# A change to a kernel

A Trainium2 kernel in raw Bass. Each change is traced through the code before it is run; then its result is given, and at the end why.

## The inputs

From the reference program:

~~~python
kernel_name = 'mk_vit_tower_postln_d2_tok_img1024_r4_964632'
~~~

The reference program's inputs, by name, type and shape:

~~~text
x: float32 [4, 512, 256, 4]
L0_tok_W0: float32 [512, 256]
L0_tok_W1: float32 [512, 256]
L0_tok_Wo: float32 [256, 512]
L0_attn_Wq: float32 [256, 256]
L0_attn_bq: float32 [256]
L0_attn_Wk: float32 [256, 256]
L0_attn_bk: float32 [256]
L0_attn_Wv: float32 [256, 256]
L0_attn_bv: float32 [256]
L0_attn_Wo: float32 [256, 256]
L0_attn_bo: float32 [256]
L0_ffn_w_gate: float32 [1024, 256]
L0_ffn_w_up: float32 [1024, 256]
L0_ffn_w_down: float32 [256, 1024]
L1_attn_Wq: float32 [256, 256]
L1_attn_bq: float32 [256]
L1_attn_Wk: float32 [256, 256]
L1_attn_bk: float32 [256]
L1_attn_Wv: float32 [256, 256]
L1_attn_bv: float32 [256]
L1_attn_Wo: float32 [256, 256]
L1_attn_bo: float32 [256]
L1_ffn_wg: float32 [256, 8]
L1_ffn_fc1_w: float32 [8, 1024, 256]
L1_ffn_fc1_b: float32 [8, 1024]
L1_ffn_fc2_w: float32 [8, 1024, 256]
L1_ffn_fc2_b: float32 [8, 256]
L1_ffn_ln_gamma: float32 [256]
L1_ffn_ln_beta: float32 [256]
~~~

## The kernel

This version passes the check below. Parts that the changes do not touch are left out, as marked.

~~~python
from contextlib import ExitStack
import concourse.bass as bass
import numpy as np
from concourse import mybir
F32 = mybir.dt.float32
BF16 = mybir.dt.bfloat16
U32 = mybir.dt.uint32
ALU = mybir.AluOpType
ACT = mybir.ActivationFunctionType
AX = mybir.AxisListType
P = 128
B, S, D = 4, 512, 256
N = B * S
KD = D // P
NT = S // P
NTT = N // P
DE = 512
ME = DE // P
H, DH = 16, 16
SLOT = 32
HG = P // SLOT
NG = H // HG
HB = P // DH
NB = H // HB
Q_PARTS = (0, 0, 1, 0, 2, 1)
K_PARTS = (0, 1, 0, 2, 0, 1)
KS = len(Q_PARTS) * DH
KM = KS + 3
HALF_WINDOW = 64
I0 = 1024
MI = I0 // P
E, HE = 8, 1024
MH = HE // P
CAP = 2 * int(1.25 * ((N + E - 1) // E))
CT = CAP // P
ROWS = E * CAP
HC = CAP // 2
EPS_LN = 1e-5
EPS_Q = 1e-5
EPS_GATE = 1.1920929e-07
MAGIC = 1.5 * 2.0 ** 23
MASKED = -1.0e30
C_ID, C_TRI, C_ONE, C_REV, C_IDX, C_END = 0, 128, 256, 384, 512, 640
M_CAUSAL, M_WINDOW, M_END = 0, S, S + 2 * P
WINDOW, CAUSAL = 0, 1
LAG, TURN = 5, 2
def q_range(kind, kt):
    if kind == CAUSAL:
        return kt * P, S
    return max(0, kt * P - HALF_WINDOW), min(S, (kt + 1) * P + HALF_WINDOW)
def k_range(kind, t):
    if kind == CAUSAL:
        return 0, (t + 1) * P
    return max(0, t * P - HALF_WINDOW), min(S, (t + 1) * P + HALF_WINDOW)
def build(nc, xT, w01, wtok, wattn, wo, battn, brow, wq0, wdn, wgate, consts, masks, w1, w2, b1, b2, lnrow, out):
    disp = nc.dram_tensor("dispatched_rows", (ROWS, D), F32, kind="Internal").ap()
    ydram = nc.dram_tensor("expert_rows", (ROWS + P, D), F32, kind="Internal").ap()
    ctx = ExitStack()
    with ctx:
        def sb(name, shape, dt=F32):
            return ctx.enter_context(nc.sbuf_tensor(name, shape, dt))
        def sem(name):
            return ctx.enter_context(nc.semaphore(name))
        cst = sb("cst", [P, C_END])
# ... lines 65 to 74 left out
        qdn = sb("qdn", [P, MI, D], BF16)
        gatew = sb("gatew", [P, KD, E])
        h3 = sb("h3", [P, NTT, D])
        logits = sb("logits", [P, NTT, E])
        x_sb = sb("x_sb", [P, KD, S])
        h = sb("h", [P, NT, D])
        res = sb("res", [P, NT, D])
        hT = sb("hT", [P, KD, S])
        att = sb("att", [P, NT, D])
        attT = sb("attT", [P, KD, S])
        lnx = att
        stat = sb("stat", [P, 4, 6])
        mv = sb("mv", [P, NTT, 2])
        rstd = sb("rstd", [P, NTT, 2])
        small = sb("small", [P, 32])
        wsc = sb("wsc", [P, 16])
        neg_half = sb("neg_half", [P, 4])
        ident = cst[:, C_ID:C_ID + P]
        ones = cst[:, C_ONE:C_ONE + P]
        ps = ctx.enter_context(nc.psum_tensor("ps", [P, 8, 512], F32))
        def bank(i):
            return ps[:, i, :]
        for_x, for_tok, for_attn, for_ffn, for_cst = (sem(n) for n in (
            "for_x", "for_tok", "for_attn", "for_ffn", "for_cst"))
        prep = sem("prep")
        prep_act = sem("prep_act")
        prep_pe = sem("prep_pe")
        prep_pool = sem("prep_pool")
        zeroed = sem("zeroed")
        routed = sem("routed")
        route_pe = sem("route_pe")
        route_act = sem("route_act")
        dve_route = sem("dve_route")
        scattered = sem("scattered")
        gathered = sem("gathered")
        pos_first = sem("pos_first")
        stored = sem("stored")
        wa_in = sem("wa_in")
        go = [sem(f"go{i}") for i in range(3)]
        arrived = sem("arrived")
        bs = {n: sem(n) for n in (
            "gu_mm", "relu_done", "hid_done", "h0_mm", "h0_done",
            "hT_mm0", "hT_done0", "hT_mm1", "hT_done1", "hT_mm2", "hT_done2",
            "fq_done", "fq_mm", "fqT_done", "fgu_mm", "fsq_done", "fh_done", "fq2_done", "fq2_mm", "fq2T_done",
            "fdn_mm", "lg_mm", "lg_done", "x_in", "keep_done", "dve_chain", "act_chain", "pool_chain")}
        for l in range(2):
            for n in ("qk_mm", "ev_done", "p1_done", "rest_done", "p2_done", "part_done", "stack_in0", "stack_in1",
                      "nmax_in0", "nmax_in1", "nparts_done", "nrow_done", "v_mm", "v_done", "s_mm", "max_done", "nm_mm",
                      "st_mm", "exp_done", "sel_done", "pv_mm", "ot_done", "ob_mm", "o_done", "oT_mm", "oT_done",
                      "pr_mm", "res_done"):
                bs[f"{n}{l}"] = sem(f"{n}{l}")
        for l in range(3):
            for n in ("lns_done", "var_done", "rstd_done", "ln_done"):
                bs[f"{n}{l}"] = sem(f"{n}{l}")
        batch_range = range(arrived.num, max(s.num for s in bs.values()) + 1)
        assert len(batch_range) == len(bs) + 1
        e_arrived = sem("e_arrived")
        es = {n: sem(n) for n in ("wb_in", "xT_mm", "xT_done", "f1_mm", "silu_done", "f2_mm", "y_done", "y_out",
                                  "wa_next")}
        expert_range = range(e_arrived.num, max(s.num for s in es.values()) + 1)
        assert len(expert_range) == len(es) + 1
        c_arrived = sem("c_arrived")
        cs = {n: sem(n) for n in ("mix_done", "hb_done", "n1_done", "pos_done", "cvar_done", "crstd_done", "cn_done", "out_done", "c_chain",
                                  "fin_done")}
        combine_range = range(c_arrived.num, max(s.num for s in cs.values()) + 1)
        assert len(combine_range) == len(cs) + 1
        def turn_ends(eng, gate, turn, counter, clear=None):
            if clear is not None:
                eng.wait_ge(counter, 4)
                eng.sem_clear(clear)
                eng.sem_inc(gate, 1)
            else:
                eng.sem_inc(counter, 1)
                eng.wait_ge(gate, turn + 1)
        with ExitStack() as c2:
            def sb2(name, shape, dt=F32):
                return c2.enter_context(nc.sbuf_tensor(name, shape, dt))
            relu_g = att[:, :, :].rearrange("p (a t) d -> p a (t d)", a=2)
            hid = sb2("hid", [P, ME, S])
            qs = sb2("qs", [P, H, S], BF16)
            ks = sb2("ks", [P, H, S], BF16)
            proj = sb2("proj", [P, 2, S])
            parts = sb2("parts", [P, 2 * NB, 3, S], BF16)
            vaug = sb2("vaug", [P, NT, H * SLOT])
            nmax = sb2("nmax", [P, 2, HG, NT])
            nrest = sb2("nrest", [P, HG, NT])
            nparts = sb2("nparts", [P, 2, NT, 3 * HG], BF16)
            nrows = sb2("nrows", [3 * HG, 2, S], BF16)
            junk = sb2("junk", [P, 2, S], BF16)
            probs = sb2("probs", [P, 3, HG, S])
            oT = sb2("oT", [P, NG, S])
            rsum = sb2("rsum", [P, NT, H])
            fq = sb2("fq", [P, D])
            fqb = sb2("fqb", [P, 2, D], BF16)
            fqT = sb2("fqT", [P, 2, KD, P], BF16)
            fr = hid[:, 0:2, :].rearrange("p a n -> p (a n)")
            fsq = hid[:, 2:4, :].rearrange("p a n -> p (a n)")
            fh = sb2("fh", [P, I0])
            fq2 = sb2("fq2", [P, I0], BF16)
            fq2T = sb2("fq2T", [P, MI, P], BF16)
            zero_rows = h3[:, NTT - 2:NTT, :]
            wgu_f = [v[:, :, :].rearrange("p g s -> p (g s)").bitcast(F32)[:, 0:KD * I0] for v in (qs, ks)]
            wdn_f = oT[:, :, :].rearrange("p g s -> p (g s)")
            with nc.Block() as block:
                @block.sync
                def _(sp):
                    for n in range(2):
                        sp.dma_start(wgu_f[n], wq0[n]).then_inc(for_ffn, 16)
                    sp.dma_start(wdn_f, wdn).then_inc(for_ffn, 16)
                    for k in range(KD):
                        sp.dma_start(tokw[:, k, :], w01[:, k, :]).then_inc(for_tok, 16)
                        sp.dma_start(x_sb[:, k, :], xT[0, k * P:(k + 1) * P, 0:S]).then_inc(for_x, 16)
                    sp.dma_start(tokwo[:, :, :], wtok).then_inc(for_tok, 16)
                    sp.wait_ge(prep_pool, 1)
                    for c in range(ROWS // (2 * P)):
                        sp.dma_start(disp[c * 2 * P:(c + 1) * 2 * P, :].rearrange("(p r) d -> p r d", r=2),
                                     zero_rows).then_inc(zeroed, 16)
                    sp.dma_start(ydram[ROWS:ROWS + P, :], zero_rows[:, 0, :]).then_inc(zeroed, 16)
                    def stack(l):
                        for blk in range(NB):
                            for part, ready in enumerate(("p1_done", "p2_done", "part_done")):
                                for is_k in range(2):
                                    i = 2 * blk + is_k
                                    sp.wait_ge(bs[f"{ready}{l}"], i + 1)
                                    dst, order = (ks, K_PARTS) if is_k else (qs, Q_PARTS)
                                    for r in range(len(order)):
                                        if order[r] == part:
                                            sp.dma_start(dst[r * DH:(r + 1) * DH, blk * HB:(blk + 1) * HB, :],
                                                         parts[:, i, part, :]).then_inc(bs[f"stack_in{blk}{l}"], 16)
                        for g in range(NG):
                            sp.wait_ge(bs[f"nrow_done{l}"], g + 1)
                            sp.dma_start(qs[KS:KM, g * HG:(g + 1) * HG, :], nrows[:, g % 2, :]
                                         ).then_inc(bs[f"nmax_in{g % 2}{l}"], 16)
                    with sp.Fori(0, B) as b:
                        sp.wait_ge(bs["gu_mm"], ME)
                        sp.dma_start(x_sb[:, :, :], xT[0, :, bass.ds((b + 1) % B * S, S)].rearrange(
                            "(k p) n -> p k n", p=P)).then_inc(bs["x_in"], 16)
                        stack(0)
                        stack(1)
                        sp.wait_ge(bs["x_in"], 16)
                        turn_ends(sp, go[0], b, arrived, clear=batch_range)
                @block.gpsimd
                def _(pool):
                    pool.memset(zero_rows[:, :, :], 0.0).then_inc(prep_pool, 1)
                    pool.memset(neg_half[:, :], -0.5)
                    pool.memset(vaug[:, :, :], 0.0).then_inc(prep_pool, 1)
                    pool.wait_ge(prep_pool, 2)
                    pool.memset(vaug[:, :, :].rearrange("p t (h s) -> p (t h) s", s=SLOT)[:, :, DH:DH + 1],
                                1.0).then_inc(prep_pool, 1)
                    def second_parts(l):
                        for i in range(2 * NB):
                            pool.wait_ge(bs[f"rest_done{l}"], i + 1)
                            pool.tensor_copy(parts[:, i, 1, :], proj[:, i % 2, :]).then_inc(bs[f"p2_done{l}"], 1)
                    def residual(l, ready, count):
                        for t in range(NT):
                            if ready is not None:
                                pool.wait_ge(bs[ready], count + t)
                            pool.tensor_tensor(res[:, t, :], h[:, t, :], ar[l][:, D:2 * D],
                                               ALU.add).then_inc(bs[f"res_done{l}"], 1)
                    def select(kind, l):
                        for u in range(NG * NT):
                            kt = u % NT
                            lo, hi = q_range(kind, kt)
                            pool.wait_ge(bs[f"exp_done{l}"], 2 * u + 2)
                            cuts = []
                            if kind == CAUSAL:
                                cuts.append((0, P, 0, 1, -1))
                            else:
                                cut = kt * P + HALF_WINDOW - lo
                                cuts.append((0, cut, lo - kt * P + HALF_WINDOW, 1, -1))
                                cuts.append((cut, hi - lo, 0, -1, 1))
                            for i, (a, z, base, step, mult) in enumerate(cuts):
                                part = probs[:, u % 3, :, a:z]
                                ins = pool.affine_select(out=part, in_=part, compare_op=ALU.is_ge, fill=0.0,
                                                         base=base, pattern=[[0, HG], [step, z - a]],
                                                         channel_multiplier=mult)
                            ins.then_inc(bs[f"sel_done{l}"], 1)
                    def rstds(n, rows):
                        for t in range(rows):
                            pool.wait_ge(bs[f"var_done{n}"], t + 1)
                            pool.tensor_tensor(rstd[:, t, 0:1], mv[:, t, 1:2], neg_half[:, 0:1],
                                               ALU.pow).then_inc(bs[f"rstd_done{n}"], 1)
                    with pool.Fori(0, B) as b:
                        pool.wait_ge(for_attn, 16 * 8)
                        second_parts(0)
                        residual(0, "h0_done", 1)
                        select(WINDOW, 0)
                        rstds(0, NT)
                        rstds(1, NT)
                        second_parts(1)
                        residual(1, "ln_done1", 1)
                        select(CAUSAL, 1)
                        rstds(2, NT)
                        pool.wait_ge(zeroed, 16 * (ROWS // (2 * P) + 1))
                        for t in range(NT):
                            pool.wait_ge(bs["ln_done2"], t + 1)
                            pool.tensor_copy(h3[:, bass.ds(b * NT + t, 1), :], h[:, t:t + 1, :]
                                             ).then_inc(bs["keep_done"], 1)
                        pool.wait_ge(bs["keep_done"], NT)
                        turn_ends(pool, go[0], b, arrived)
                @block.scalar
                def _(act):
                    act.dma_start(cst[:, :], consts).then_inc(for_cst, 16)
                    act.dma_start(fh[:, 0:M_END], masks).then_inc(for_cst, 16)
                    for l in range(2):
                        act.dma_start(aw[l][:, :, :], wattn[l]).then_inc(for_attn, 16)
                        act.dma_start(awo[l][:, :, :], wo[l]).then_inc(for_attn, 16)
                        act.dma_start(ab[l][:, :], battn[l]).then_inc(for_attn, 16)
                        act.dma_start(ar[l][:, :], brow[l]).then_inc(for_attn, 16)
                    act.dma_start(gatew[:, :, :], wgate).then_inc(for_cst, 16)
                    def turned(n, l):
                        for t in range(NT):
                            act.wait_ge(bs[f"hT_mm{n}"], t + 1)
                            act.activation(hT[:, :, t * P:(t + 1) * P],
                                           bank(6 + t % 2)[:, 0:KD * P].rearrange("p (k n) -> p k n", k=KD),
                                           ACT.Copy).then_inc(bs[f"hT_done{n}"], 1)
                    def attention(kind, l):
                        for i in range(2 * NB):
                            act.wait_ge(bs[f"qk_mm{l}"], i + 1)
                            if i >= 2:
                                act.wait_ge(bs[f"part_done{l}"], i - 1)
                            kw = dict(bias=ab[l][:, i:i + 1], scale=1.0 if i % 2 else DH ** -0.5)
                            act.activation(proj[:, i % 2, :], bank(i % 4), ACT.Identity,
                                           **kw).then_inc(bs[f"ev_done{l}"], 1)
                            act.activation(parts[:, i, 0, :], bank(i % 4), ACT.Identity,
                                           **kw).then_inc(bs[f"p1_done{l}"], 1)
                        def maxima_rows(g):
                            act.wait_ge(bs[f"nm_mm{l}"], g + 1)
                            if g >= 2:
                                act.wait_ge(bs[f"nmax_in{g % 2}{l}"], 16 * (g // 2))
                            act.activation(nrows[:, g % 2, :], bank(7).bitcast(BF16)[0:3 * HG, 0:S],
                                           ACT.Copy).then_inc(bs[f"nrow_done{l}"], 1)
                        for u in range(NG * NT):
                            g, kt = divmod(u, NT)
                            lo, hi = q_range(kind, kt)
                            if u == 0:
                                maxima_rows(0)
                            if u >= 3:
                                act.wait_ge(bs[f"pv_mm{l}"], u - 2)
                            for half in range(2):
                                v = 2 * u + half
                                pair = 2 * (1 - half)
                                if (v + LAG - TURN) % (2 * NT) == 0 and v < 2 * NT * (NG - 1):
                                    maxima_rows((v + LAG - TURN) // (2 * NT))
                                act.wait_ge(bs[f"st_mm{l}"], v + 1)
                                act.activation(probs[:, u % 3, pair:pair + 2, 0:hi - lo],
                                               ps[:, 2 * (v % 2):2 * (v % 2) + 2, 0:hi - lo],
                                               ACT.Exp).then_inc(bs[f"exp_done{l}"], 1)
                            if kt == 1 and g:
                                act.wait_ge(bs[f"pv_mm{l}"], NT * g)
                                act.activation(oT[:, g - 1, :], bank(6), ACT.Copy).then_inc(bs[f"ot_done{l}"], 1)
                        act.wait_ge(bs[f"pv_mm{l}"], NT * NG)
                        act.activation(oT[:, NG - 1, :], bank(6), ACT.Copy).then_inc(bs[f"ot_done{l}"], 1)
                        for t in range(NT):
                            act.wait_ge(bs[f"oT_mm{l}"], t + 1)
                            act.activation(attT[:, :, t * P:(t + 1) * P],
                                           bank(6 + t % 2)[:, 0:KD * P].rearrange("p (k n) -> p k n", k=KD),
                                           ACT.Copy).then_inc(bs[f"oT_done{l}"], 1)
                    with act.Fori(0, B) as b:
                        for m in range(ME):
                            act.wait_ge(bs["gu_mm"], m + 1)
                            if m >= 2:
                                act.wait_ge(bs["hid_done"], m - 1)
                            act.activation(relu_g[:, m % 2, :], bank(2 * (m % 2)),
                                           ACT.Relu).then_inc(bs["relu_done"], 1)
                        turned(0, 0)
                        act.wait_ge(for_attn, 16 * 8)
                        attention(WINDOW, 0)
                        def gate_squares(t):
                            act.wait_ge(bs["fq_mm"], t + 1)
                            if t >= 2:
                                act.wait_ge(bs["fgu_mm"], t - 1)
                            act.activation(fqT[:, t % 2, :, :],
                                           bank(6 + t % 2).bitcast(BF16)[:, 0:KD * P].rearrange(
                                               "p (k n) -> p k n", k=KD), ACT.Copy).then_inc(bs["fqT_done"], 1)
                            act.wait_ge(bs["fgu_mm"], t + 1)
                            act.activation(hid[:, 0:2, :], ps[:, 0:2, :],
                                           ACT.Relu).then_inc(bs["act_chain"], 1)
                            act.wait_ge(bs["act_chain"], t + 1)
                            if t:
                                act.wait_ge(bs["fh_done"], t)
                            act.activation(fsq, fr, ACT.Square).then_inc(bs["fsq_done"], 1)
                        gate_squares(0)
                        for t in range(NT):
                            if t + 1 < NT:
                                gate_squares(t + 1)
                            act.wait_ge(bs["fq2_mm"], t + 1)
                            if t:
                                act.wait_ge(bs["fdn_mm"], t)
# ... lines 364 to 372 left out
                def _(pe):
# ... lines 374 to 384 left out
                    def attention(kind, l, hT_ready):
# ... lines 386 to 405 left out
                        def scores(g, t, pair):
# ... lines 407 to 410 left out
                            for j in (pair, pair + 1):
# ... lines 412 to 414 left out
                                hd = g * HG + j
                                mm(bank(4 + j % 2)[:, 0:hi - lo], qs[0:KS, hd, t * P:(t + 1) * P],
                                   ks[0:KS, hd, lo:hi], start=True, stop=True).then_inc(bs[f"s_mm{l}"], 1)
                        def maxima(g):
                            pe.wait_ge(bs[f"nparts_done{l}"], g + 1)
# ... lines 420 to 425 left out
                        def scores_T(g, kt, half):
# ... lines 427 to 434 left out
                            for i in range(2):
                                j = pair + i
                                hd = g * HG + j
                                ins = mm(bank(2 * (v % 2) + i)[:, 0:hi - lo], ks[0:KM, hd, kt * P:(kt + 1) * P],
                                         qs[0:KM, hd, lo:hi], start=True, stop=True)
                            ins.then_inc(bs[f"st_mm{l}"], 1)
                        def values(g, kt):
# ... lines 442 to 479 left out
                        def heads_turn(t):
                            pe.wait_ge(bs[f"o_done{l}"], t + 1)
                            if t >= 2:
                                pe.wait_ge(bs[f"oT_done{l}"], t - 1)
                            for k in range(KD):
                                ins = pe.transpose(bank(6 + t % 2)[:, k * P:(k + 1) * P],
                                                   att[:, t, k * P:(k + 1) * P], ident)
                            ins.then_inc(bs[f"oT_mm{l}"], 1)
                        def project(t):
                            pe.wait_ge(bs[f"oT_done{l}"], t + 1)
                            if t >= 2:
                                pe.wait_ge(bs[f"lns_done{2 * l}"], t - 1)
                            for k in range(KD):
                                ins = mm(bank(t % 2)[:, 0:D], attT[:, k, t * P:(t + 1) * P], awo[l][:, k, :],
                                         start=(k == 0), stop=(k == KD - 1))
                            ins.then_inc(bs[f"pr_mm{l}"], 1)
                        for s in range(NT + 2):
                            if s < NT:
                                heads_back(s)
                            if 1 <= s < NT + 1:
                                heads_turn(s - 1)
                            if s >= 2:
                                project(s - 2)
                    pe.wait_ge(prep, 1)
                    mm(bank(7)[:, 0:4], ones, wsc[:, 0:4], start=True, stop=True).then_inc(prep_pe, 1)
                    pe.wait_ge(for_x, 16 * 2)
                    pe.wait_ge(for_tok, 16 * 3)
                    pe.wait_ge(for_cst, 16 * 3)
                    pe.wait_ge(prep_pool, 3)
                    pe.wait_ge(prep, 2)
                    with pe.Fori(0, B) as b:
                        for m in range(ME):
                            if m >= 2:
                                pe.wait_ge(bs["hid_done"], m - 1)
                            for n in range(2):
                                c = n * DE + m * P
                                for k in range(KD):
                                    ins = mm(bank(2 * (m % 2) + n), tokw[:, k, c:c + P], x_sb[:, k, :],
                                             start=(k == 0), stop=(k == KD - 1))
                            ins.then_inc(bs["gu_mm"], 1)
                        turn0 = turn(0, "h0_done")
                        pe.wait_ge(bs["hid_done"], ME)
                        for t in range(NT + 1):
                            if t < NT:
                                if t >= 2:
                                    pe.wait_ge(bs["h0_done"], t - 1)
                                for m in range(ME):
                                    ins = mm(bank(4 + t % 2)[:, 0:D], hid[:, m, t * P:(t + 1) * P], tokwo[:, m, :],
                                             start=(m == 0), stop=(m == ME - 1))
                                ins.then_inc(bs["h0_mm"], 1)
                            if t:
                                turn0(t - 1)
                        pe.wait_ge(for_attn, 16 * 8)
                        attention(WINDOW, 0, "hT_done0")
                        def f_turn(t):
                            pe.wait_ge(bs["fq_done"], t + 1)
                            if t >= 2:
                                pe.wait_ge(bs["fqT_done"], t - 1)
                            for k in range(KD):
                                ins = pe.transpose(bank(6 + t % 2).bitcast(BF16)[:, k * P:(k + 1) * P],
                                                   fqb[:, t % 2, k * P:(k + 1) * P], identb[:, :])
                            ins.then_inc(bs["fq_mm"], 1)
                        def f_up(t):
                            pe.wait_ge(bs["fqT_done"], t + 1)
                            if t:
                                pe.wait_ge(bs["fh_done"], t)
                            else:
                                pe.wait_ge(bs["lns_done0"], NT)
                            for n in range(4):
                                for k in range(KD):
                                    ins = mm(bank(n), fqT[:, t % 2, k, :], qgu[:, k, n * 512:(n + 1) * 512],
                                             start=(k == 0), stop=(k == KD - 1))
                            ins.then_inc(bs["fgu_mm"], 1)
                        def f_turn2(t):
                            pe.wait_ge(bs["fq2_done"], t + 1)
# ... lines 555 to 576 left out
                            f_down(t)
                        for t in range(NT):
                            turn1(t)
                        attention(CAUSAL, 1, "hT_done1")
                        turn2 = turn(2, "ln_done2")
                        for t in range(NT):
                            turn2(t)
                        pe.wait_ge(bs["hT_done2"], NT)
                        for t in range(NT):
                            for k in range(KD):
                                ins = mm(bank(4)[:, t * E:(t + 1) * E], hT[:, k, t * P:(t + 1) * P], gatew[:, k, :],
                                         start=(k == 0), stop=(k == KD - 1))
                        ins.then_inc(bs["lg_mm"], 1)
                        pe.wait_ge(bs["lg_mm"], 1)
                        turn_ends(pe, go[0], b, arrived)
                @block.vector
                def _(dve):
                    done = [0]
                    def link(ins):
                        done[0] += 1
                        ins.then_inc(bs["dve_chain"], 1)
                        dve.wait_ge(bs["dve_chain"], done[0])
                    dve.wait_ge(for_ffn, 16 * 3)
                    dve.wait_ge(for_cst, 48)
                    dve.wait_ge(prep_pool, 3)
                    link(dve.memset(wsc[:, :], 0.0))
                    ws = (wgu_f[0], wgu_f[1], wdn_f)
                    for n, w in enumerate(ws):
                        ins = dve.tensor_reduce(wsc[:, n:n + 1], w, AX.X, ALU.add, apply_absolute_value=True)
                    ins.then_inc(prep, 1)
                    dve.tensor_copy(identb[:, :], ident)
                    dve.tensor_copy(maskb[:, :], fh[:, 0:M_END])
                    dve.tensor_copy(trib[:, :], cst[:, C_TRI:C_TRI + 2 * P])
                    dve.wait_ge(prep_pe, 1)
                    link(dve.tensor_scalar(wsc[:, 4:8], bank(7)[:, 0:4], 1.0 / (I0 * D), EPS_Q, ALU.mult, ALU.max))
                    link(dve.reciprocal(wsc[:, 8:12], wsc[:, 4:8]))
                    for n, w in enumerate(ws):
                        q = qgu[:, :, n * I0:(n + 1) * I0] if n < 2 else qdn[:, :, :]
                        link(dve.tensor_scalar(w, w, wsc[:, 8 + n:9 + n], MAGIC, ALU.mult, ALU.add))
                        link(dve.tensor_scalar(w, w, MAGIC + 1.0, MAGIC - 1.0, ALU.min, ALU.max))
                        link(dve.tensor_scalar(q, w.rearrange("p (k n) -> p k n", k=q.shape[1]), MAGIC, None,
                                               ALU.subtract))
                    link(dve.tensor_tensor(wsc[:, 12:13], wsc[:, 4:5], wsc[:, 4:5], ALU.mult))
                    link(dve.tensor_tensor(wsc[:, 12:13], wsc[:, 12:13], wsc[:, 5:6], ALU.mult))
                    link(dve.tensor_scalar(wsc[:, 13:14], wsc[:, 6:7], 1.0 / 127.0, None, ALU.mult))
                    dve.wait_ge(for_attn, 16 * 8)
                    for l in range(2):
                        ab_q = ab[l][:, :].rearrange("p (b c) -> p b c", c=2)[:, :, 0:1]
                        link(dve.tensor_scalar(ab_q, ab_q, DH ** -0.5, None, ALU.mult))
                    link(dve.memset(ks[KS:KM, :, :], 1.0))
                    dve.nop().then_inc(prep, 1)
                    dve.sem_clear(bs["dve_chain"])
                    done[0] = 0
                    def ln_sum(n, t, psum, res_in, scale=None):
                        o = lnx[:, t, :]
                        if scale is None:
                            ins = dve.tensor_tensor(o, psum, res_in, ALU.add)
                        else:
                            ins = dve.scalar_tensor_tensor(o, psum, scale, res_in, ALU.mult, ALU.add)
                        ins.then_inc(bs[f"lns_done{n}"], 1)
                        dve.wait_ge(bs[f"lns_done{n}"], t + 1)
                        link(dve.bn_stats(stat[:, t % 2, :], o))
                        link(dve.bn_aggr(mv[:, t, :], stat[:, t % 2, :]))
                        dve.tensor_scalar(mv[:, t, 1:2], mv[:, t, 1:2], EPS_LN, None,
                                          ALU.add).then_inc(bs[f"var_done{n}"], 1)
                    def ln_out(n, t):
                        dve.wait_ge(bs[f"rstd_done{n}"], t + 1)
                        dve.tensor_scalar(h[:, t, :], lnx[:, t, :], mv[:, t, 0:1], rstd[:, t, 0:1], ALU.subtract,
                                          ALU.mult).then_inc(bs[f"ln_done{n}"], 1)
                    def attention(kind, l):
                        def remainders(blk):
                            for i in range(2 * blk, 2 * blk + 2):
# ... lines 649 to 706 left out
                    def quant(t):
                        c = small[:, 8 * (t % 4):8 * (t % 4) + 8]
                        dve.wait_ge(bs["ln_done0"], t + 1)
                        link(dve.tensor_reduce(c[:, 0:1], h[:, t, :], AX.X, ALU.max, apply_absolute_value=True))
                        link(dve.tensor_scalar(c[:, 0:1], c[:, 0:1], EPS_Q, 1.0 / 127.0, ALU.max, ALU.mult))
                        link(dve.reciprocal(c[:, 1:2], c[:, 0:1]))
                        link(dve.tensor_scalar(fq[:, :], h[:, t, :], c[:, 1:2], MAGIC, ALU.mult, ALU.add))
                        if t >= 2:
                            dve.wait_ge(bs["fq_mm"], t - 1)
                        dve.tensor_scalar(fqb[:, t % 2, :], fq[:, :], MAGIC, 127.0, ALU.subtract,
                                          ALU.min).then_inc(bs["fq_done"], 1)
                        link(dve.tensor_tensor(c[:, 2:3], c[:, 0:1], c[:, 0:1], ALU.mult))
                        link(dve.tensor_tensor(c[:, 2:3], c[:, 2:3], c[:, 0:1], ALU.mult))
                        link(dve.tensor_tensor(c[:, 2:3], c[:, 2:3], wsc[:, 12:13], ALU.mult))
# ... lines 721 to 725 left out
                                          ALU.mult).then_inc(bs["fh_done"], 1)
                        dve.wait_ge(bs["fh_done"], t + 1)
                        link(dve.tensor_reduce(c[:, 3:4], fh[:, :], AX.X, ALU.max, apply_absolute_value=True))
                        link(dve.tensor_tensor(c[:, 3:4], c[:, 3:4], c[:, 2:3], ALU.mult))
                        link(dve.tensor_scalar(c[:, 3:4], c[:, 3:4], EPS_Q, None, ALU.max))
                        link(dve.reciprocal(c[:, 4:5], c[:, 3:4]))
                        link(dve.tensor_tensor(c[:, 4:5], c[:, 4:5], c[:, 2:3], ALU.mult))
                        link(dve.tensor_scalar(c[:, 4:5], c[:, 4:5], 127.0, None, ALU.mult))
                        link(dve.tensor_tensor(c[:, 5:6], c[:, 3:4], wsc[:, 13:14], ALU.mult))
                        link(dve.tensor_scalar(fh[:, :], fh[:, :], c[:, 4:5], MAGIC, ALU.mult, ALU.add))
                        if t:
                            dve.wait_ge(bs["fq2_mm"], t)
                        dve.tensor_scalar(fq2[:, :], fh[:, :], MAGIC, 127.0, ALU.subtract,
                                          ALU.min).then_inc(bs["fq2_done"], 1)
                    with dve.Fori(0, B) as b:
                        for m in range(ME):
                            dve.wait_ge(bs["relu_done"], m + 1)
                            dve.tensor_tensor(hid[:, m, :], bank(2 * (m % 2) + 1), relu_g[:, m % 2, :],
                                              ALU.mult).then_inc(bs["hid_done"], 1)
                        for t in range(NT):
                            dve.wait_ge(bs["h0_mm"], t + 1)
                            dve.tensor_copy(h[:, t, :], bank(4 + t % 2)[:, 0:D]).then_inc(bs["h0_done"], 1)
                        dve.wait_ge(for_attn, 16 * 8)
                        attention(WINDOW, 0)
                        quant(0)
                        quant(1)
                        hidden(0)
                        for t in range(NT):
                            if t + 2 < NT:
                                quant(t + 2)
                            if t + 1 < NT:
                                hidden(t + 1)
                            dve.wait_ge(bs["fdn_mm"], t + 1)
                            ln_sum(1, t, bank(5)[:, 0:D], h[:, t, :], scale=small[:, 8 * t + 5:8 * t + 6])
                            ln_out(1, t)
                        attention(CAUSAL, 1)
                        dve.wait_ge(bs["lg_mm"], 1)
                        dve.tensor_copy(logits[:, bass.ds(b * NT, NT), :],
                                        bank(4)[:, 0:NT * E].rearrange("p (t e) -> p t e", e=E)
                                        ).then_inc(bs["lg_done"], 1)
                        dve.wait_ge(bs["lg_done"], 1)
                        turn_ends(dve, go[0], b, arrived)
                        done[0] = 0
        with ExitStack() as c3:
            def sb3(name, shape, dt=F32):
                return c3.enter_context(nc.sbuf_tensor(name, shape, dt))
            R = {n: sb3(f"r_{n}", [P, NTT, E]) for n in ("e", "p", "q", "m0", "m1", "t0")}
# ... lines 773 to 794 left out
            with nc.Block() as block:
                def load_weights(eng, e, s, sem_):
                    eng.dma_start(w1s[:, s, :, :], w1[bass.ds(e, 1), :, :, :].rearrange("o p k n -> p (o k) n")
                                  ).then_inc(sem_, 16)
                    eng.dma_start(w2s[:, s, :, :], w2[bass.ds(e, 1), :, :, :].rearrange("o p k n -> p (o k) n")
                                  ).then_inc(sem_, 16)
                    eng.dma_start(b2s[:, s, :], b2[bass.ds(e, 1), :, :].rearrange("o p n -> p (o n)")
                                  ).then_inc(sem_, 16)
                def load_rows(eng, e, s, sem_):
                    eng.dma_start(dx[:, s, :, :], dx_v[bass.ds(e, 1), :, :, :].rearrange("o p t d -> p (o t) d")
                                  ).then_inc(sem_, 16)
                @block.sync
                def _(sp):
                    sp.dma_start(b1s[:, :, :], b1).then_inc(wa_in, 16)
                    sp.dma_start(lnr[:, :], lnrow).then_inc(wa_in, 16)
                    load_weights(sp, 0, 0, wa_in)
                    sp.wait_ge(scattered, 16 * 2 * NTT)
                    load_rows(sp, 0, 0, wa_in)
                    with sp.Fori(0, E // 2) as i:
                        load_weights(sp, i * 2 + 1, 1, es["wb_in"])
                        load_rows(sp, i * 2 + 1, 1, es["wb_in"])
                        nxt = (i * 2 + 2) % E
                        sp.wait_ge(es["f2_mm"], CT)
                        sp.wait_ge(es["y_done"], CT)
                        load_weights(sp, nxt, 0, es["wa_next"])
                        load_rows(sp, nxt, 0, es["wa_next"])
                        for j in range(2):
                            sp.wait_ge(es["y_done"], CT * (j + 1))
                            sp.dma_start(y_v[bass.ds(i * 2 + j, 1), :, :, :].rearrange("o p t d -> p (o t) d"),
                                         ysb[:, :, :]).then_inc(es["y_out"], 16)
                        sp.wait_ge(es["y_out"], 32)
                        sp.wait_ge(es["wa_next"], 64)
                        turn_ends(sp, go[1], i, e_arrived, clear=expert_range)
                @block.gpsimd
                def _(pool):
                    pool.wait_ge(routed, 1)
                    for t in range(NTT):
                        for k in range(2):
                            pool.indirect_dma_start(
                                out=disp, out_offset=bass.IndirectOffsetOnAxis(ap=posu[:, k, t:t + 1], axis=0),
                                in_=h3[:, t, :], in_offset=None, bounds_check=ROWS - 1,
                                oob_is_err=False).then_inc(scattered, 16)
                    with pool.Fori(0, E // 2) as i:
                        turn_ends(pool, go[1], i, e_arrived)
# ... lines 839 to 887 left out
                def _(act):
                    act.wait_ge(route_act, 1)
                    act.activation(R["e"][:, :, :], R["t0"][:, :, :], ACT.Exp).then_inc(route_act, 1)
                    act.wait_ge(wa_in, 16 * 6)
                    with act.Fori(0, E // 2) as i:
                        for s in range(2):
                            for m in range(MH):
                                n = s * MH + m
                                act.wait_ge(es["f1_mm"], n + 1)
                                if m == 0 and s:
                                    act.wait_ge(es["f2_mm"], CT)
                                act.activation(hTe[:, m, :].rearrange("p (a n) -> p a n", a=2),
                                               ps[:, 2 * (n % 2):2 * (n % 2) + 2, 0:HC], ACT.Silu,
                                               bias=b1s[:, bass.ds(i * 2 + s, 1), m:m + 1].rearrange(
                                                   "p a b -> p (a b)")).then_inc(es["silu_done"], 1)
                        act.wait_ge(es["silu_done"], 2 * MH)
                        turn_ends(act, go[1], i, e_arrived)
                @block.vector
                def _(dve):
                    done = [0]
                    def link(ins):
                        done[0] += 1
                        ins.then_inc(dve_route, 1)
                        dve.wait_ge(dve_route, done[0])
                    def bc(v):
                        return v.rearrange("p (t o) -> p t o", o=1).to_broadcast([P, NTT, E])
# ... lines 914 to 923 left out
                    for k in range(2):
# ... lines 925 to 934 left out
                        if k == 0:
                            link(dve.tensor_scalar(R["t0"][:, :, :], m[:, :, :], -4.0, None, ALU.mult))
                            link(dve.tensor_tensor(R["q"][:, :, :], cur[:, :, :], R["t0"][:, :, :], ALU.add))
                            cur = R["q"]
                    dve.nop().then_inc(route_pe, 1)
                    link(dve.tensor_tensor(rc[:, 5, :], rc[:, 3, :], rc[:, 4, :], ALU.add))
                    link(dve.tensor_scalar(rc[:, 5, :], rc[:, 5, :], EPS_GATE, None, ALU.max))
# ... lines 942 to 1007 left out
                def _(sp):
                    with sp.Fori(0, B) as b:
                        sp.wait_ge(cs["fin_done"], NT)
                        sp.dma_start(outv[bass.ds(b, 1), :, :, :].rearrange("o p t d -> p (o t) d"),
                                     n2).then_inc(cs["out_done"], 16)
                        sp.wait_ge(cs["out_done"], 16)
                        turn_ends(sp, go[2], b, c_arrived, clear=combine_range)
                @block.gpsimd
                def _(pool):
                    def gather(t):
                        for k in range(2):
                            pool.indirect_dma_start(
                                out=y_at[k][:, t, :], out_offset=None, in_=ydram,
                                in_offset=bass.IndirectOffsetOnAxis(ap=pos_turn[:, k, t:t + 1], axis=0)
                            ).then_inc(gathered, 16)
                    pool.tensor_copy(pos_turn[:, :, :], posu[:, :, 0:NT]).then_inc(pos_first, 1)
                    pool.wait_ge(pos_first, 1)
                    for t in range(NT):
                        gather(t)
                    with pool.Fori(0, B) as b:
                        pool.wait_ge(gathered, (b + 1) * (16 * 2 * NT))
                        pool.tensor_copy(pos_turn[:, :, :], posu[:, :, bass.ds((b + 1) % B * NT, NT)]
                                         ).then_inc(cs["pos_done"], 1)
                        for t in range(NT):
                            pool.tensor_tensor(hb[:, t:t + 1, :], h3[:, bass.ds(b * NT + t, 1), :],
                                               lnr[:, D:2 * D].rearrange("p (o d) -> p o d", o=1),
                                               ALU.add).then_inc(cs["hb_done"], 1)
                        for t in range(2 * NT):
                            if t < NT:
                                if t == 0:
                                    pool.wait_ge(cs["pos_done"], 1)
                                pool.wait_ge(cs["mix_done"], NT + t + 1)
                                gather(t)
                            pool.wait_ge(cs["cvar_done"], t + 1)
                            pool.tensor_tensor(rstd[:, t, 0:1], mv[:, t, 1:2], neg_half[:, 0:1],
                                               ALU.pow).then_inc(cs["crstd_done"], 1)
                        pool.wait_ge(cs["crstd_done"], 2 * NT)
                        turn_ends(pool, go[2], b, c_arrived)
                    pool.wait_ge(gathered, 16 * 2 * (NTT + NT))
                @block.scalar
                def _(act):
                    with act.Fori(0, B) as b:
                        turn_ends(act, go[2], b, c_arrived)
                @block.tensor
                def _(pe):
                    with pe.Fori(0, B) as b:
                        turn_ends(pe, go[2], b, c_arrived)
# ... lines 1055 to 1057 left out
                    def link(ins):
                        done[0] += 1
                        ins.then_inc(cs["c_chain"], 1)
                        dve.wait_ge(cs["c_chain"], done[0])
                    def moments(n, x):
                        link(dve.bn_stats(stat[:, n % 2, :], x))
                        link(dve.bn_aggr(mv[:, n, :], stat[:, n % 2, :]))
                        dve.tensor_scalar(mv[:, n, 1:2], mv[:, n, 1:2], EPS_LN, None,
                                          ALU.add).then_inc(cs["cvar_done"], 1)
                    with dve.Fori(0, B) as b:
                        def tile(v, t):
                            return v[:, bass.ds(b * NT + t, 1), :].rearrange("p o d -> p (o d)")
# ... lines 1070 to 1098 left out
def kernel(**inputs):
# ... lines 1100 to 1102 left out
    def rows(w):
        return w.reshape(-1, P, w.shape[1]).transpose(1, 0, 2)
    def wide(*vs):
        return np.broadcast_to(np.concatenate(vs)[None], (P, sum(v.size for v in vs)))
    def by_dim(w):
        return w.reshape(-1, NB, HB, DH).swapaxes(2, 3).reshape(w.shape)
# ... lines 1109 to 1128 left out
    ins = {
# ... lines 1130 to 1132 left out
        "wattn": np.stack(wattn), "wo": np.stack(wo), "battn": np.stack(battn), "brow": np.stack(brow),
        "wq0": np.stack([rows(a["L0_ffn_w_gate"].T).reshape(P, -1), rows(a["L0_ffn_w_up"].T).reshape(P, -1)]),
        "wdn": rows(a["L0_ffn_w_down"].T).reshape(P, -1),
        "wgate": rows(a["L1_ffn_wg"]),
        "consts": consts, "masks": masks,
        "w1": a["L1_ffn_fc1_w"].transpose(0, 2, 1).reshape(E, KD, P, HE).transpose(0, 2, 1, 3),
# ... lines 1139 to 1145 left out
    aps = [nc.dram_tensor(n, v.shape, mybir.dt.from_np(v.dtype), kind="ExternalInput").ap() for n, v in ins.items()]
    out = nc.dram_tensor("out", (B, S, D), F32, kind="ExternalOutput").ap()
# ... lines 1148 to 1150 left out
~~~

## The check

Each version is built for the chip and then run in the instruction-level simulator with its race detector on. The run must end, and the outputs must be finite and agree with the reference within bounds. A version can fail by a data race, a semaphore race, a deadlock, NaN or inf, wrong values, a read of memory that it has not written, or a refusal by the build. The simulator fills memory that was never written with NaN and refuses most reads of bytes that still belong to an earlier tile. The race detector takes semaphore waits and drains, with what follows from them, as order. Queue order serves between TensorE's matmuls and transposes, except in the row-tile case below; on another engine it does not order a compute instruction's write after an earlier compute instruction's read, whatever the distance. It also counts as data races, when nothing orders them, two engines on one PSUM bank and 32-partition quadrant, reads included; two matmuls from different row tiles of one tiling mode into one bank and quadrant; and two Pool instructions in which different Q7 cores both read or both write the same 16 partitions, the cores being counted from each operand's start partition. A wait on an engine's compute instruction covers its earlier compute instructions. Most reads of SBUF or PSUM bytes last written under another tensor's name are refused, padding included.

## Change 1, to the kernel above

~~~diff
--- before.py
+++ after.py
@@ -94,8 +94,9 @@
         ps = ctx.enter_context(nc.psum_tensor("ps", [P, 8, 512], F32))
         def bank(i):
             return ps[:, i, :]
-        for_x, for_tok, for_attn, for_ffn, for_cst = (sem(n) for n in (
-            "for_x", "for_tok", "for_attn", "for_ffn", "for_cst"))
+        for_x, for_tok, for_attn, for_cst = (sem(n) for n in ("for_x", "for_tok", "for_attn", "for_cst"))
+        for_ffn = [sem(f"for_ffn_{n}") for n in ("gate", "up", "down")]
+        keys_read = sem("keys_read")
         prep = sem("prep")
         prep_act = sem("prep_act")
         prep_pe = sem("prep_pe")
@@ -179,13 +180,14 @@
                 @block.sync
                 def _(sp):
                     for n in range(2):
-                        sp.dma_start(wgu_f[n], wq0[n]).then_inc(for_ffn, 16)
-                    sp.dma_start(wdn_f, wdn).then_inc(for_ffn, 16)
+                        sp.dma_start(wgu_f[n], wq0[n]).then_inc(for_ffn[n], 16)
+                    sp.dma_start(wdn_f, wdn).then_inc(for_ffn[2], 16)
                     for k in range(KD):
                         sp.dma_start(tokw[:, k, :], w01[:, k, :]).then_inc(for_tok, 16)
                         sp.dma_start(x_sb[:, k, :], xT[0, k * P:(k + 1) * P, 0:S]).then_inc(for_x, 16)
                     sp.dma_start(tokwo[:, :, :], wtok).then_inc(for_tok, 16)
                     sp.wait_ge(prep_pool, 1)
+                    sp.wait_ge(for_attn, 16 * 9)
                     for c in range(ROWS // (2 * P)):
                         sp.dma_start(disp[c * 2 * P:(c + 1) * 2 * P, :].rearrange("(p r) d -> p r d", r=2),
                                      zero_rows).then_inc(zeroed, 16)
@@ -221,6 +223,8 @@
                     pool.wait_ge(prep_pool, 2)
                     pool.memset(vaug[:, :, :].rearrange("p t (h s) -> p (t h) s", s=SLOT)[:, :, DH:DH + 1],
                                 1.0).then_inc(prep_pool, 1)
+                    pool.wait_ge(keys_read, 1)
+                    pool.memset(ks[KS:KM, :, :], 1.0).then_inc(prep_pool, 1)
                     def second_parts(l):
                         for i in range(2 * NB):
                             pool.wait_ge(bs[f"rest_done{l}"], i + 1)
@@ -255,7 +259,7 @@
                             pool.tensor_tensor(rstd[:, t, 0:1], mv[:, t, 1:2], neg_half[:, 0:1],
                                                ALU.pow).then_inc(bs[f"rstd_done{n}"], 1)
                     with pool.Fori(0, B) as b:
-                        pool.wait_ge(for_attn, 16 * 8)
+                        pool.wait_ge(for_attn, 16 * 9)
                         second_parts(0)
                         residual(0, "h0_done", 1)
                         select(WINDOW, 0)
@@ -276,12 +280,14 @@
                 def _(act):
                     act.dma_start(cst[:, :], consts).then_inc(for_cst, 16)
                     act.dma_start(fh[:, 0:M_END], masks).then_inc(for_cst, 16)
+                    for n in range(3):
+                        act.wait_ge(for_ffn[n], 16)
                     for l in range(2):
                         act.dma_start(aw[l][:, :, :], wattn[l]).then_inc(for_attn, 16)
                         act.dma_start(awo[l][:, :, :], wo[l]).then_inc(for_attn, 16)
                         act.dma_start(ab[l][:, :], battn[l]).then_inc(for_attn, 16)
                         act.dma_start(ar[l][:, :], brow[l]).then_inc(for_attn, 16)
-                    act.dma_start(gatew[:, :, :], wgate).then_inc(for_cst, 16)
+                    act.dma_start(gatew[:, :, :], wgate).then_inc(for_attn, 16)
                     def turned(n, l):
                         for t in range(NT):
                             act.wait_ge(bs[f"hT_mm{n}"], t + 1)
@@ -338,7 +344,7 @@
                             act.activation(relu_g[:, m % 2, :], bank(2 * (m % 2)),
                                            ACT.Relu).then_inc(bs["relu_done"], 1)
                         turned(0, 0)
-                        act.wait_ge(for_attn, 16 * 8)
+                        act.wait_ge(for_attn, 16 * 9)
                         attention(WINDOW, 0)
                         def gate_squares(t):
                             act.wait_ge(bs["fq_mm"], t + 1)
@@ -504,8 +510,8 @@
                     mm(bank(7)[:, 0:4], ones, wsc[:, 0:4], start=True, stop=True).then_inc(prep_pe, 1)
                     pe.wait_ge(for_x, 16 * 2)
                     pe.wait_ge(for_tok, 16 * 3)
-                    pe.wait_ge(for_cst, 16 * 3)
-                    pe.wait_ge(prep_pool, 3)
+                    pe.wait_ge(for_cst, 16 * 2)
+                    pe.wait_ge(prep_pool, 4)
                     pe.wait_ge(prep, 2)
                     with pe.Fori(0, B) as b:
                         for m in range(ME):
@@ -529,7 +535,7 @@
                                 ins.then_inc(bs["h0_mm"], 1)
                             if t:
                                 turn0(t - 1)
-                        pe.wait_ge(for_attn, 16 * 8)
+                        pe.wait_ge(for_attn, 16 * 9)
                         attention(WINDOW, 0, "hT_done0")
                         def f_turn(t):
                             pe.wait_ge(bs["fq_done"], t + 1)
@@ -596,34 +602,35 @@
                         done[0] += 1
                         ins.then_inc(bs["dve_chain"], 1)
                         dve.wait_ge(bs["dve_chain"], done[0])
-                    dve.wait_ge(for_ffn, 16 * 3)
-                    dve.wait_ge(for_cst, 48)
-                    dve.wait_ge(prep_pool, 3)
                     link(dve.memset(wsc[:, :], 0.0))
                     ws = (wgu_f[0], wgu_f[1], wdn_f)
                     for n, w in enumerate(ws):
+                        dve.wait_ge(for_ffn[n], 16)
                         ins = dve.tensor_reduce(wsc[:, n:n + 1], w, AX.X, ALU.add, apply_absolute_value=True)
                     ins.then_inc(prep, 1)
+                    dve.wait_ge(for_cst, 16 * 2)
                     dve.tensor_copy(identb[:, :], ident)
                     dve.tensor_copy(maskb[:, :], fh[:, 0:M_END])
                     dve.tensor_copy(trib[:, :], cst[:, C_TRI:C_TRI + 2 * P])
                     dve.wait_ge(prep_pe, 1)
                     link(dve.tensor_scalar(wsc[:, 4:8], bank(7)[:, 0:4], 1.0 / (I0 * D), EPS_Q, ALU.mult, ALU.max))
                     link(dve.reciprocal(wsc[:, 8:12], wsc[:, 4:8]))
-                    for n, w in enumerate(ws):
+                    for n in (1, 0, 2):
+                        w = ws[n]
                         q = qgu[:, :, n * I0:(n + 1) * I0] if n < 2 else qdn[:, :, :]
                         link(dve.tensor_scalar(w, w, wsc[:, 8 + n:9 + n], MAGIC, ALU.mult, ALU.add))
                         link(dve.tensor_scalar(w, w, MAGIC + 1.0, MAGIC - 1.0, ALU.min, ALU.max))
                         link(dve.tensor_scalar(q, w.rearrange("p (k n) -> p k n", k=q.shape[1]), MAGIC, None,
                                                ALU.subtract))
+                        if n == 1:
+                            dve.nop().then_inc(keys_read, 1)
                     link(dve.tensor_tensor(wsc[:, 12:13], wsc[:, 4:5], wsc[:, 4:5], ALU.mult))
                     link(dve.tensor_tensor(wsc[:, 12:13], wsc[:, 12:13], wsc[:, 5:6], ALU.mult))
                     link(dve.tensor_scalar(wsc[:, 13:14], wsc[:, 6:7], 1.0 / 127.0, None, ALU.mult))
-                    dve.wait_ge(for_attn, 16 * 8)
+                    dve.wait_ge(for_attn, 16 * 9)
                     for l in range(2):
                         ab_q = ab[l][:, :].rearrange("p (b c) -> p b c", c=2)[:, :, 0:1]
                         link(dve.tensor_scalar(ab_q, ab_q, DH ** -0.5, None, ALU.mult))
-                    link(dve.memset(ks[KS:KM, :, :], 1.0))
                     dve.nop().then_inc(prep, 1)
                     dve.sem_clear(bs["dve_chain"])
                     done[0] = 0
@@ -745,7 +752,7 @@
                         for t in range(NT):
                             dve.wait_ge(bs["h0_mm"], t + 1)
                             dve.tensor_copy(h[:, t, :], bank(4 + t % 2)[:, 0:D]).then_inc(bs["h0_done"], 1)
-                        dve.wait_ge(for_attn, 16 * 8)
+                        dve.wait_ge(for_attn, 16 * 9)
                         attention(WINDOW, 0)
                         quant(0)
                         quant(1)
~~~

### Trace

1. The diff, hunk by hunk.
 - Semaphores: `for_ffn` becomes a list of three, and `keys_read` is new.
 - SP: each weight load increments its own `for_ffn[n]`. SP also waits `for_attn` 144 before the zeroing DMAs.
 - Pool prologue: waits `keys_read` 1, then memsets `ks[KS:KM]` (partitions 96 to 98), giving `prep_pool` 4. In the loop, `for_attn` goes 128 to 144.
 - ACT: waits all three `for_ffn` before the attention weight loads. `gatew` now increments `for_attn`. The loop wait is 144.
 - PE: `for_cst` 48 to 32, `prep_pool` 3 to 4, `for_attn` 144.
 - DVE prologue: the three leading waits are removed. A `for_ffn[n]` wait comes before each reduce, and `for_cst` 32 comes after the reduces. Quantization order becomes 1, 0, 2, with a nop incrementing `keys_read` after n = 1. The DVE memset of `ks` goes. `for_attn` is 144, in the loop too.

2. Semaphore names and ranges. Five prologue semaphores become eight. `batch_range` runs from `arrived.num` to the last of `bs`; the new ones are allocated before `arrived`, so `len(bs) + 1` still holds. `bs` holds 28 + 56 + 12 = 96, `es` 9, `cs` 10. None of the new ones is cleared by a turn.

3. Counts. `for_attn` receives 2 × 4 DMAs plus `gatew`, 9 × 16 = 144, and every printed wait asks for 144. `for_cst` receives `consts` and `masks`, 32, and both printed waits ask for 32. `prep_pool` receives zero_rows, vaug zero, vaug ones and ks, which is 4. Each wait asks for the full total, so no partial DMA sum can pass.

4. Does any engine wait in a circle? SP issues the three weight loads with no wait. ACT then passes `for_ffn` and issues nine loads, and SP passes 144. DVE needs `for_ffn`, then `for_cst` and `prep_pe`. PE gives `prep_pe` after `prep` 1. DVE finishes n = 1 and increments `keys_read`; Pool then gives `prep_pool` 4, which PE awaits with `prep` 2. DVE reaches `prep` 2 after `for_attn`. No cycle exists in the printed lines.

5. What did the removed DVE waits cover? They stood ahead of the reduces, and therefore ahead of `ins.then_inc(prep, 1)`. In the old code `prep` ≥ 1 implied `for_cst` ≥ 48, `prep_pool` ≥ 3 and all of `for_ffn`. In the new code `prep` ≥ 1 implies, of these, only the three `for_ffn` semaphores.

6. Who relies on `prep` 1? PE:
 `pe.wait_ge(prep, 1)`
 `mm(bank(7)[:, 0:4], ones, wsc[:, 0:4], start=True, stop=True).then_inc(prep_pe, 1)`
 `ones` is `cst[:, C_ONE:C_ONE + P]`, columns 256 to 383 of `cst`. The writer is ACT's `act.dma_start(cst[:, :], consts).then_inc(for_cst, 16)`. PE's own `pe.wait_ge(for_cst, 16 * 2)` stands after this matmul, following the `for_x` and `for_tok` waits.

7. Is there another path from the `cst` DMA's completion to this matmul? DVE's `dve.wait_ge(for_cst, 16 * 2)` comes after the reduce that carries the increment; that increment fires when the reduce completes, whatever DVE awaits afterwards. ACT waits on `for_ffn` after issuing `consts`, but gives nothing to `prep`. The weight loads come from SP, a different queue, and the Trainium skill (DMA: Bandwidth & Descriptors) says nothing orders DMAs across the engines except a completion semaphore. So `for_ffn` reaching 16 says nothing about `cst`. The lines 374 to 384 at the head of the PE block are left out; the printed prologue waits follow the helper definitions, and no printed line shows an earlier `for_cst` wait. The read of `ones` and the DMA write of `cst` are unordered. This holds on every schedule as a missing ordering, although in time the smaller `consts` load probably lands before the 1 MiB weight loads, giving correct values.

8. The Pool memset of `ks[96:99]`. Is the DVE read of `wgu_f[1]`, which lies on the first 8192 of `ks`'s 16384 bytes per partition, finished? Each step for n = 1 is linked, so DVE has waited on its completion before the nop increments `keys_read`. The write-after-read is closed by that. A start at partition 96 is a quadrant start, and Pool touches SBUF only.

9. Its neighbour on Pool is `pool.memset(vaug...[DH:DH+1], 1.0).then_inc(prep_pool, 1)`, start partition 0, where core 6 writes partitions 96 to 111. The new memset starts at 96, where the check's counting gives core 0 partitions 96 to 111. Is there a wait on `prep_pool` 3 between them? Pool waits only `prep_pool` 2 earlier and `keys_read` 1. DVE, which gives `keys_read`, no longer waits `prep_pool` 3. SP's `prep_pool` 1 does not reach either. Two different cores write one group of 16 partitions with no order, which the check also names a data race. The first vaug memset, covered by the `prep_pool` 2 wait, is ordered.

10. Later readers of the moved bytes. PE score matmuls read `ks[96:99]` after `prep_pool` 4. The stacking DMAs write partitions 0 to 95 of `ks` after `p1_done`, which follows PE work past `prep` 2, so DVE's in-place writes are over. `gatew` is read by PE after `for_attn` 144.

11. Remaining DVE prologue. `identb`, `maskb` and `trib` are read from `cst` and `fh` after `for_cst` 32. In-place scaling of `w` follows `prep_pe`, itself after `prep` 1 and the reduces. Order 1, 0, 2 touches disjoint ranges, and `wsc[:, 8 + n]` is written before by a linked reciprocal. The scalar results do not depend on the order.

12. Weighing. Nothing points to a hang, a count error or a build refusal. Two orderings are missing: the `cst` load against PE's `ones` matmul, met first since it is in the prologue before `prep_pe`, and Pool's vaug-ones memset against the `ks` memset, met later. Both belong to the same class. The forecast is a data race, reported on the read of `cst` by the first matmul.

Verdict before the run: it fails with a data race (chance of passing: 4 in 100).

### Result

The version failed with a data race.

~~~text
RaceCondition: Single-core race (core 0)
READ(cst) without proper synchronization with prior op WRITE(cst) that updates for_cst to 16, but this READ only waited on for_cst >= 0. The prior op is SDMA packets on HWDGE queue of Activation (qActDynamicHW) engines 0,1,2,3,4,5,6,7,8,9,10,11,12,13,14,15 (#0 on engine 0).
Prior Instruction I-393 : ACT DMACopy out=[dt.float32@cst_set:[[640, 128], [1, 640]]] in=[dt.float32@consts_set:[[640, 128], [1, 640]]] queue=qActDynamicHW mode=Copy oob_is_err=True cce_op=AluOpType.bypass single_packet=False ant_dge_precooked=True  update:S[for_cst]+=16
Current Instruction I-731 :  PE Matmult wait:S[prep]>=1 out=[dt.float32@ps_set+3584:[[4096, 128], [1, 4]]] in=[dt.float32@wsc_set:[[16, 128], [1, 4]], dt.float32@cst_set+256:[[640, 128], [1, 128]]] start_tensor_calc=True stop_tensor_calc=True tile_size=(128, 128) tile_position=(0, 0)  update:S[prep_pe]++1
~~~

## Trying a fix

Steps 5 to 7 found this: I-731, waiting only on `prep` 1, reads `cst` from column 256 while I-393's increment of `for_cst` goes unawaited. PE must await 32 before that matmul. Step 9's Pool pair also lacks order; a `prep_pool` 3 wait supplies it.

~~~diff
--- before.py
+++ after.py
@@ -224,4 +224,5 @@
                     pool.memset(vaug[:, :, :].rearrange("p t (h s) -> p (t h) s", s=SLOT)[:, :, DH:DH + 1],
                                 1.0).then_inc(prep_pool, 1)
+                    pool.wait_ge(prep_pool, 3)
                     pool.wait_ge(keys_read, 1)
                     pool.memset(ks[KS:KM, :, :], 1.0).then_inc(prep_pool, 1)
@@ -507,9 +508,9 @@
                             if s >= 2:
                                 project(s - 2)
+                    pe.wait_ge(for_cst, 16 * 2)
                     pe.wait_ge(prep, 1)
                     mm(bank(7)[:, 0:4], ones, wsc[:, 0:4], start=True, stop=True).then_inc(prep_pe, 1)
                     pe.wait_ge(for_x, 16 * 2)
                     pe.wait_ge(for_tok, 16 * 3)
-                    pe.wait_ge(for_cst, 16 * 2)
                     pe.wait_ge(prep_pool, 4)
                     pe.wait_ge(prep, 2)
~~~

Both `for_cst` loads are issued before ACT waits on anything, so the earlier PE wait can always end at 32 and orders the read of `ones`. The three Pool increments precede the new `prep_pool` wait, so it also ends, and no count changes. The order that the removed DVE `prep_pool` wait gave DVE's later writes of `vaug` comes through PE's `prep_pool` 4. What is left is a hidden reader in the left-out lines, a small risk. Chance of passing: 91 in 100.

The patched version passed the check.

The pass confirms that the moved PE wait closes the reported race, and that neither it nor the added Pool wait hangs the run; the patched version was not run on a chip. It cures the fault and keeps the change. PE's first matmul now also awaits `masks`, counted on the same `for_cst`. Returning DVE's `for_cst` wait to before the last reduce would also order that read; this was not run. The Pool wait was not tested alone, so its need is not proven by a run.

## Why change 1 failed

The rule, from the Trainium skill (DMA: Bandwidth & Descriptors), is that only the full completion increment says a load has landed. Before the change, DVE's `dve.wait_ge(for_cst, 48)` stood ahead of the reduce that increments `prep`, and so vouched for `cst` to PE. On a chip nothing would hold the matmul for a late `cst` load, and wrong scale sums could follow; not run.

The trace in hindsight. The forecast was right. Steps 5 to 7 decided it, and the message names exactly that pair.
Step 3 is false in "Each wait asks for the full total": `prep_pool` totals 4, yet SP waits for 1 and Pool for 2. Those are compute increments, so its DMA sums of 144 and 32 stand.
Step 9's second fault follows from the check's rule on Q7 cores. The patched version waits `prep_pool` 3 between the two memsets, but no message confirms the fault. Steps 4 and 7 rest partly on unseen PE lines; the message settles that none of them waits on `for_cst` before the first matmul.

To carry over. When a wait is moved below an instruction whose increment other engines use, list every load or write that increment used to vouch for and find what else orders it before each consumer. When a memset moves to Pool, count the Q7 cores from its start partition; where a different core wrote the same 16 partitions in an earlier Pool instruction, look for a wait that orders the two.
